# A change to a kernel

A Trainium2 kernel in Tile for eight cores. Each change is traced through the code before it is run; then its result is given, and at the end why.

## The inputs

From the reference program:

~~~python
kernel_name = 'mk_macaron_d2_jaxref_r8_5182d2'
~~~

The reference program's inputs, by name, type and shape, before any split over the cores:

~~~text
L0_attn_hidden_states: bfloat16 [2, 1024, 256]
L0_attn_Wq: bfloat16 [256, 256]
L0_attn_Wk: bfloat16 [256, 256]
L0_attn_Wv: bfloat16 [256, 256]
L0_attn_Wo: bfloat16 [256, 256]
L0_ffn_proj1: bfloat16 [1024, 256]
L0_ffn_proj1_bias: bfloat16 [1024]
L0_ffn_proj2: bfloat16 [256, 1024]
L0_ffn_proj2_bias: bfloat16 [256]
L0_ffn_gate_w: bfloat16 [256, 8]
L1_attn_Wq: bfloat16 [2048, 256]
L1_attn_Wk: bfloat16 [512, 256]
L1_attn_Wv: bfloat16 [512, 256]
L1_attn_Wo: bfloat16 [256, 2048]
L1_attn_bo: bfloat16 [256]
L1_ffn_W1: bfloat16 [6, 1024, 256]
L1_ffn_B1: bfloat16 [6, 1024]
L1_ffn_W2: bfloat16 [6, 256, 1024]
L1_ffn_B2: bfloat16 [6, 256]
L1_ffn_LN_G: bfloat16 [5, 256]
L1_ffn_LN_B: bfloat16 [5, 256]
~~~

## The kernel

This version passes the check below.

~~~python
import numpy as np
import ml_dtypes
from contextlib import ExitStack
from concourse import mybir, bass
from concourse.masks import make_identity
dt = mybir.dt
AF = mybir.ActivationFunctionType
ALU = mybir.AluOpType
AX = mybir.AxisListType
BF = dt.bfloat16
F32 = dt.float32
EPS = 1e-5
BETA = 0.5
LO, HI = 1e-20, 1e20
def input_shard_spec():
    return {}
def _tables():
    t = np.arange(8)[:, None] + 8 * np.arange(128)[None, :]
    p = np.arange(128)
    inv = 1.0 / (10000.0 ** (np.arange(0, 16, 2, dtype=np.float64) / 16.0))
    ang = t[:, None, :] * inv[p % 8][None, :, None]
    sgn = np.where(p % 16 < 8, -1.0, 1.0)[None, :, None]
    cs = np.concatenate([np.cos(ang), np.sin(ang) * sgn], axis=2).astype(np.float32)
    R, r = p // 16, p % 16
    q = np.arange(16)
    c = np.arange(8)
    m = (8 * r + R)[None, :, None] <= (8 * q[None, None, :] + c[:, None, None])
    neg = np.zeros((8, 128, 128), np.float32)
    for g in range(4):
        neg[:, 32 * g:32 * g + 16, :] = np.where(m, 0.0, -1e30).transpose(0, 2, 1)
    eye = np.tile((p[:, None] % 32 == q[None, :]).astype(np.float32), (8, 1, 4))
    hm = np.concatenate([p[:, None] // 16 == c[None, :], (p[:, None] // 16) % 2 == np.arange(2)[None, :]],
                        axis=1).astype(np.float32)
    key = (128 * np.arange(8)[:, None, None] + 8 * np.arange(16)[None, None, :]
           + np.arange(8)[None, :, None]).reshape(-1)
    full = (key[None, None, :] <= t[:, :, None]).astype(ml_dtypes.bfloat16)
    f32 = np.concatenate([cs, np.tile(hm, (8, 1, 1))], axis=2)
    eye1 = np.tile(np.repeat((p[:, None] == q[None, :]).astype(np.float32), 4, axis=1), (8, 1, 1))
    b16 = np.concatenate([neg, eye, eye1], axis=2).astype(ml_dtypes.bfloat16)
    tab = np.concatenate([f32, np.ascontiguousarray(b16).view(np.float32)], axis=2)
    return np.ascontiguousarray(tab), full
def kernel(tc, ins, outs):
    nc = tc.nc
    out = outs[0]
    V, S, G, T = nc.vector, nc.scalar, nc.gpsimd, nc.tensor
    tab_np, full_np = _tables()
    tab_d = nc.inline_tensor(tab_np, name="tables")
    full_d = nc.inline_tensor(full_np, name="full_mask")
    GRP = [list(range(8))]
    with tc.sbuf_pool(name="const", bufs=1) as cp, \
            tc.sbuf_pool(name="work", bufs=2) as wp, \
            tc.psum_pool(name="psum", bufs=1) as pp, \
            tc.manual_schedule(engines={mybir.EngineType.Pool, mybir.EngineType.PE, mybir.EngineType.SP,
                                        mybir.EngineType.Activation, mybir.EngineType.DVE}):
        ab = {"es": ExitStack()}
        def banks(nm):
            ab["es"].close()
            ab["es"] = ExitStack()
            ab["pool"] = ab["es"].enter_context(tc.psum_pool(name=nm, bufs=1))
        def A(shape):
            return ab["pool"].tile(shape, F32, name="A", tag="A", bufs=4)
        def A2():
            return ab["pool"].tile([128, 2, 512], F32, name="AA", tag="AA", bufs=2)
        banks("psA0")
        def Y(shape, dtype=F32):
            return pp.tile(shape, dtype, name="Y", tag="Y", bufs=2)
        def TP(shape, dtype=BF):
            return pp.tile(shape, dtype, name="T", tag="T", bufs=2)
        def W(shape, dtype, tag, bufs=2):
            return wp.tile(shape, dtype, name=tag, tag=tag, bufs=bufs)
        es0 = ExitStack()
        ap0 = es0.enter_context(tc.sbuf_pool(name="a0", bufs=1))
        pida = nc.scalar.partition_id()
        def wT(src, kt, cols, nm, pool=cp, eng=None):
            t_ = pool.tile([128, kt, cols], BF, name=nm)
            (eng or nc.sync).dma_start_transpose(out=t_[:], in_=src[:, :])
            return t_
        xb = ap0.tile([128, 2, 256], BF, name="xb")
        Xv = ins["L0_attn_hidden_states"].rearrange("b (p j) d -> j p b d", j=8)
        nc.scalar.dma_start(out=xb[:], in_=Xv[bass.ds(pida, 1)].rearrange("j p b d -> (j p) b d"))
        wz = ap0.tile([128, 512], BF, name="wz")
        V.memset(wz[:], 0.0)
        p1r = cp.tile([128, 1024], BF, name="p1r")
        V.memset(p1r[:], 0.0)
        nc.scalar.dma_start(out=p1r[0:1, :], in_=ins["L0_ffn_proj1_bias"].rearrange("(a p) -> a p", a=1))
        b2p = cp.tile([128, 256], BF, name="b2p")
        nc.scalar.dma_start(out=b2p[:], in_=ins["L0_ffn_proj2_bias"][:].partition_broadcast(128))
        tab = cp.tile([128, 394], F32, name="tab")
        nc.scalar.dma_start(out=tab[:], in_=tab_d[bass.ds(pida, 1)].rearrange("j p f -> (j p) f"))
        cs = tab[:, 0:256].rearrange("p (a f) -> p a f", a=2)
        hm = tab[:, 256:266]
        mneg = tab[:, 266:330].bitcast(BF)
        eye = tab[:, 330:362].bitcast(BF).rearrange("p (h q) -> p h q", q=16)
        eye1 = tab[:, 362:394].bitcast(BF)
        def table(func):
            S.preload_act_table(func)
        table(AF.Gelu)
        p1T = wT(ins["L0_ffn_proj1"], 2, 1024, "p1T")
        p2T = wT(ins["L0_ffn_proj2"], 8, 256, "p2T")
        vecg = ap0.tile([20, 128], BF, name="vecg")
        nc.sync.dma_start(out=vecg[0:10], in_=ins["L1_ffn_LN_G"].rearrange("n (a p) -> (n a) p", p=128))
        nc.sync.dma_start(out=vecg[10:20], in_=ins["L1_ffn_LN_B"].rearrange("n (a p) -> (n a) p", p=128))
        b1r = ap0.tile([128, 1024], BF, name="b1r")
        V.memset(b1r[:], 0.0)
        nc.sync.dma_start(out=b1r[0:6, :], in_=ins["L1_ffn_B1"][:, :])
        wkT = wT(ins["L0_attn_Wk"], 2, 256, "wkT", ap0)
        wvT = wT(ins["L0_attn_Wv"], 2, 256, "wvT", ap0)
        wqT = wT(ins["L0_attn_Wq"], 2, 256, "wqT", ap0)
        W1T = [wT(ins["L1_ffn_W1"][i], 2, 1024, f"W1T{i}") for i in range(2)]
        idn = cp.tile([128, 128], BF, name="idn")
        make_identity(nc, idn[:])
        nhalf = cp.tile([128, 1], F32, name="nhalf")
        G.memset(nhalf[:], -0.5)
        ones = cp.tile([128, 1], F32, name="ones")
        G.memset(ones[:], 1.0)
        stl = [cp.tile([128, 9], F32, name=f"st{k}") for k in range(4)]
        for k in range(4):
            V.memset(stl[k][:, 6:8], 0.0)
            V.memset(stl[k][:, 8:9], 256.0 * EPS)
        def warm(n, lhsT=None):
            for _ in range(n):
                T.matmul(out=A([128, 512])[:], lhsT=wz[:, 0:128] if lhsT is None else lhsT, rhs=wz[:],
                         start=True, stop=True)
        warm(13)
        onr = cp.tile([128, 128], BF, name="onr")
        V.memset(onr[:], 1.0)
        cnt = [0]
        x0 = [xb[:, 0, :], xb[:, 1, :]]
        xt = [[cp.tile([128, 256], F32, name=f"x{k}_{b}")[:] for b in range(2)] for k in range(3)]
        nh1 = [cp.tile([128, 256], BF, name=f"nh1_{b}") for b in range(2)]
        nb1 = [cp.tile([128, 256], BF, name=f"nb1_{b}") for b in range(2)]
        nbs = cp.tile([128, 256], BF, name="nbs")
        h1t = cp.tile([128, 8, 128], BF, name="h1t")
        def ln_stat(src):
            st = stl[cnt[0] % 4]
            cnt[0] += 1
            mv = W([128, 2], F32, "mv", 4)
            rs = W([128, 1], F32, "rs", 4)
            V.bn_stats(out=st[:, 0:6], in_=src)
            V.bn_aggr(out=mv[:], in_=st[:])
            G.tensor_tensor(out=rs[:], in0=mv[:, 1:2], in1=nhalf[:], op=ALU.pow)
            if GAP:
                GAP.pop(0)()
            return mv, rs
        def ln_norm(src, mv, rs, nh=None):
            if nh is None:
                nh = W([128, 256], BF, "nh", 4)
            V.tensor_scalar(out=nh[:], in0=src, scalar1=mv[:, 0:1], scalar2=rs[:],
                            op0=ALU.subtract, op1=ALU.mult)
            return nh
        def ln_hat(src, nh=None):
            return ln_norm(src, *ln_stat(src), nh)
        def to_T(nh, dst):
            evac(trans(nh), dst, None)
        def evac(tp, dst=None, off=BETA):
            if dst is None:
                dst = W([128, 2, 128], BF, "nT")[:]
            if off is None:
                V.tensor_copy(out=dst, in_=tp[:])
            else:
                V.tensor_scalar(out=dst, in0=tp[:], scalar1=off, scalar2=None, op0=ALU.add)
            return dst
        def trans(nh):
            tp = TP([128, 2, 128])
            for k in range(2):
                T.transpose(out=tp[:, k, :], in_=nh[:, k * 128:(k + 1) * 128], identity=idn[:])
            return tp
        def mm1(nT, w1, brow=None, hT=None, hook=None):
            if hT is None:
                hT = W([128, 8, 128], BF, "hT", 3)
            for half in range(2):
                ps = A([128, 4, 128])
                for j in range(4):
                    hc = half * 4 + j
                    hs = slice(hc * 128, (hc + 1) * 128)
                    for k in range(2):
                        T.matmul(out=ps[:, j, :], lhsT=w1[:, k, hs], rhs=nT[:, k, :],
                                 start=k == 0, stop=k == 1 and brow is None)
                    if brow is not None:
                        T.matmul(out=ps[:, j, :], lhsT=brow[:, hs], rhs=onr[:], start=False, stop=True)
                if half == 0 and hook is not None:
                    hook()
                for j in range(0, 4, 2):
                    S.activation(out=hT[:, 4 * half + j:4 * half + j + 2, :], in_=ps[:, j:j + 2, :], func=AF.Gelu)
            return hT
        def mm2a(hT, w2, nb):
            y = Y([128, 256])
            T.matmul(out=y[:], lhsT=idn[:], rhs=nb, start=True, stop=False)
            for hc in range(5):
                T.matmul(out=y[:], lhsT=hT[:, hc, :], rhs=w2[:, hc, :], start=False, stop=False)
            return y
        def mm2b(y, hT, w2):
            for hc in range(5, 8):
                T.matmul(out=y[:], lhsT=hT[:, hc, :], rhs=w2[:, hc, :], start=False, stop=hc == 7)
        st_ = [{}, {}]
        GAP = []
        def ready(t):
            d = st_[t]
            d["nT"] = evac(trans(d["nh"]), None, d["off"])
            if d.get("nbl") is not None:
                d.pop("nbl")()
        def half_step(t, w1, w2, post, other=None):
            d = st_[t]
            hT = mm1(d["nT"], w1, p1r if w1 is p1T else None)
            y = mm2a(hT, w2, d["nb"])
            if other is not None:
                other()
            mm2b(y, hT, w2)
            post(t, y)
        def post_mid(i, nh_out=None, nb_out=None):
            def f(t, y):
                d = st_[t]
                nh = ln_hat(y[:], None if nh_out is None else nh_out[t])
                nb = W([128, 256], BF, "nb", 4) if nb_out is None else nb_out[t]
                V.tensor_tensor(out=nb[:], in0=nh[:], in1=G_b[:, i, :], op=ALU.mult)
                d.update(nh=nh, nb=nb[:], off=BETA)
                add = lambda: V.tensor_tensor(out=nb[:], in0=nb[:], in1=LB1[:, i, :], op=ALU.add)
                if nb_out is None:
                    d["nbl"] = add
                else:
                    add()
            return f
        def start1(t, src, nh_out=None, nb_out=None):
            d = st_[t]
            nh = ln_hat(src, nh_out)
            nb = W([128, 256], BF, "nb", 4) if nb_out is None else nb_out
            V.tensor_tensor(out=nb[:], in0=nh[:], in1=B2_0[:], op=ALU.add)
            d.update(nh=nh, nb=nb[:], off=BETA)
        def resid(dst, src):
            def f(t, y):
                V.scalar_tensor_tensor(out=dst[t], in0=y[:], scalar=0.5, in1=src[t], op0=ALU.mult, op1=ALU.add)
            return f
        def then(f, g):
            def h(t, y):
                f(t, y)
                g(t)
            return h
        def start0(t, src):
            d = st_[t]
            d.update(nh=ln_hat(src), nb=b2p[:], off=None)
        def flag_sum(sums, n):
            ok = W([128, n], F32, "ok", 1)
            V.tensor_scalar(out=ok[:], in0=sums, scalar1=LO, scalar2=None, op0=ALU.is_gt)
            V.scalar_tensor_tensor(out=ok[:], in0=sums, scalar=HI, in1=ok[:], op0=ALU.is_lt, op1=ALU.mult)
            okr = W([128, 1], F32, "okr", 1)
            V.tensor_reduce(out=okr[:], in_=ok[:], axis=AX.X, op=ALU.add)
            return okr
        def flag_reduce(okr):
            f = TP([1, 1], F32)
            T.matmul(out=f[:], lhsT=okr[:], rhs=ones[:], start=True, stop=True)
            fi = W([1, 1], dt.int32, "fi", 1)
            V.tensor_copy(out=fi[:], in_=f[:])
            return fi
        def load_flag(fi, n):
            _, (v,) = nc.values_load_multi_w_load_instructions(
                fi[:], min_val=0, max_val=n * 128, skip_runtime_bounds_check_because="a count of n*128 flags")
            return v
        def safe_head(fp, scale, nd):
            sm, p, pt, qf, kf, vf = (fp[k] for k in ("sm", "p", "pt", "qf", "kf", "vf"))
            for half in range(2):
                ps = A([128, 512])
                sl = slice(half * 512, half * 512 + 512)
                T.matmul(out=ps[:], lhsT=qf, rhs=kf[:, sl], start=True, stop=True)
                V.tensor_tensor(out=sm[:, sl], in0=ps[:], in1=m01[:, sl], op=ALU.mult)
            V.tensor_tensor(out=sm, in0=sm, in1=fp["mneg"], op=ALU.add)
            mx = W([128, 1], F32, "mx", 1)
            V.tensor_reduce(out=mx[:], in_=sm, axis=AX.X, op=ALU.max)
            V.tensor_scalar(out=sm, in0=sm, scalar1=mx[:], scalar2=None, op0=ALU.subtract)
            S.activation(out=p, in_=sm, func=AF.Exp, scale=scale)
            for half in range(2):
                tp = TP([128, 4, 128])
                for j in range(4):
                    T.transpose(out=tp[:, j, :], in_=p[:, (half * 4 + j) * 128:(half * 4 + j + 1) * 128],
                                identity=idn[:])
                V.tensor_copy(out=pt[:, half * 4:half * 4 + 4, :], in_=tp[:])
            c = Y([128, nd + 1])
            for kb in range(8):
                T.matmul(out=c[:], lhsT=pt[:, kb, :], rhs=vf[:, kb, :], start=kb == 0, stop=kb == 7)
            rc = W([128, 1], F32, "rcf", 1)
            V.reciprocal(out=rc[:], in_=c[:, nd:nd + 1])
            return c, rc
        def scratch(t0, t1, t2, t3, nd):
            fp = {"sm": t0.bitcast(F32), "kf": t1[:, 0:1024], "mneg": t1[:, 1024:2048],
                  "p": t2[:, 0:1024], "pt": t2[:, 1024:2048].rearrange("p (k f) -> p k f", f=128),
                  "qf": t3[:, 0:128], "cf": t3[:, 128:256],
                  "vf": t3[:, 256:256 + 8 * (nd + 1)].rearrange("p (k f) -> p k f", k=8)}
            V.tensor_scalar(out=fp["mneg"], in0=m01[:], scalar1=1.0, scalar2=3e38,
                            op0=ALU.subtract, op1=ALU.mult)
            return fp
        ap = ap0
        KG = ap.tile([128, 2, 8, 2, 128], BF, name="KG")
        VG = ap.tile([128, 2, 8, 272], BF, name="VG")
        P0 = [ap.tile([128, 16, 128], BF, name=f"P0_{k}") for k in range(8)]
        va = [ap.tile([128, 16, 17], BF, name=f"va{b}") for b in range(2)]
        kT = [ap.tile([128, 2, 128], BF, name=f"kT{b}") for b in range(2)]
        nTa = [ap.tile([128, 2, 128], BF, name=f"nTa{b}") for b in range(2)]
        qe = ap.tile([128, 2, 2, 2, 128], BF, name="qe")
        KB = ap.tile([128, 2, 2, 8, 8, 16], BF, name="KB")
        sums0 = ap.tile([128, 2, 16], F32, name="sums0")
        ctx0 = ap.tile([128, 2, 256], BF, name="ctx0")
        wkR = ap.tile([128, 2, 256], BF, name="wkR")
        wqR = ap.tile([128, 2, 256], BF, name="wqR")
        for b in range(2):
            G.memset(va[b][:, :, 16:17], 1.0)
        for kb in range(1, 6):
            G.memset(P0[kb][:, :, 0:16 * kb], 0.0)
        xa = xt[0]
        def rot(dst, src, f=G.tensor_copy):
            d4 = dst[:].rearrange("p k (h t e) -> p (k h) t e", t=2, e=8)
            s4 = src[:].rearrange("p k (h t e) -> p (k h) t e", t=2, e=8)
            for tw in range(2):
                f(out=d4[:, :, tw, :], in_=s4[:, :, 1 - tw, :])
        gT = cp.tile([128, 2, 6], F32, name="gT")
        lT = cp.tile([128, 2, 6], F32, name="lT")
        Lm = ap0.tile([128, 12, 128], BF, name="Lm")
        sel = ap0.tile([128, 6, 128], BF, name="sel")
        def prep_vec():
            gps = TP([128, 20])
            T.transpose(out=gps[:], in_=vecg[:], identity=idn[:20, :20])
            V.memset(gT[:, :, 0:1], 1.0)
            V.memset(lT[:, :, 0:1], -1.0 / 256.0)
            for k in range(2):
                V.tensor_copy(out=gT[:, k, 1:6], in_=gps[:, k:10:2])
                V.scalar_tensor_tensor(out=lT[:, k, 1:6], in0=gps[:, 10 + k:20:2], scalar=1.0 / BETA,
                                       in1=gT[:, k, 1:6], op0=ALU.mult, op1=ALU.subtract)
            V.tensor_scalar(out=lT[:, :, 1:6], in0=lT[:, :, 1:6], scalar1=1.0 / 256.0, scalar2=None, op0=ALU.mult)
            V.tensor_copy(out=Lm[:], in_=lT[:].rearrange("p k n -> p (k n)").unsqueeze(2).to_broadcast([128, 12, 128]))
            V.tensor_scalar(out=sel[:], in0=idn[:, 0:6].unsqueeze(2).to_broadcast([128, 6, 128]),
                            scalar1=1.0 / (256.0 * BETA), scalar2=None, op0=ALU.mult)
        AS = [ap0.tile([128, 2, 512], BF, name=f"AS{i}") for i in range(2)]
        def prep_pe(i, half, alloc):
            sl = slice(half * 512, half * 512 + 512)
            aps = alloc()
            for k in range(2):
                T.matmul(out=aps[:], lhsT=Lm[:, 6 * k + i, :], rhs=W1T[i][:, k, sl], start=k == 0, stop=False)
                yield None
            T.matmul(out=aps[:], lhsT=sel[:, i, :], rhs=b1r[:, sl], start=False, stop=True)
            yield aps
        def prep_dv(i, half, src, ks=(0, 1)):
            sl = slice(half * 512, half * 512 + 512)
            for k in ks:
                V.scalar_tensor_tensor(out=W1T[i][:, k, sl], in0=W1T[i][:, k, sl], scalar=gT[:, k, i:i + 1],
                                       in1=src, op0=ALU.mult, op1=ALU.add)
        def prep_act(i, half, dst):
            for aps in prep_pe(i, half, lambda: A([128, 512])):
                pass
            S.copy(out=dst, in_=aps[:])
        def prep_all():
            for i in range(2, 5):
                for half in range(2):
                    for aps in prep_pe(i, half, lambda: TP([128, 512], F32)):
                        if aps is not None:
                            prep_dv(i, half, aps[:])
                        yield
        PIECES = prep_all()
        def pieces(n):
            for _ in range(n):
                next(PIECES, None)
        cosb = cs[:, 0, :].unsqueeze(1).to_broadcast([128, 2, 128])
        sinb = cs[:, 1, :].unsqueeze(1).to_broadcast([128, 2, 128])
        def rope_mm(w, wr, nT, ps):
            for i, ww in enumerate((w, wr)):
                for d in range(2):
                    for k in range(2):
                        T.matmul(out=ps[:, i * 2 + d, :], lhsT=ww[:, k, d * 128:(d + 1) * 128],
                                 rhs=nT[:, k, :], start=k == 0, stop=k == 1)
        def rope_dve(ps, dst):
            t1 = W([128, 2, 128], F32, "rt1")
            t2 = W([128, 2, 128], F32, "rt2")
            V.tensor_tensor(out=t1[:], in0=ps[:, 0:2, :], in1=cosb, op=ALU.mult)
            V.tensor_tensor(out=t2[:], in0=ps[:, 2:4, :], in1=sinb, op=ALU.mult)
            V.tensor_tensor(out=dst, in0=t1[:], in1=t2[:], op=ALU.add)
        fin = then(resid(xa, x0), lambda t: st_[t].update(nh=ln_hat(xa[t])))
        start0(0, x0[0])
        ready(0)
        warm(2)
        start0(1, x0[1])
        h0 = mm1(st_[0]["nT"], p1T, p1r)
        prep_vec()
        rot(wkR, wkT)
        y0 = mm2a(h0, p2T, b2p[:])
        ready(1)
        mm2b(y0, h0, p2T)
        fin(0, y0)
        h1 = mm1(st_[1]["nT"], p1T, p1r)
        rot(wqR, wqT, S.copy)
        table(AF.Exp)
        to_T(st_[0]["nh"], nTa[0][:])
        y1 = mm2a(h1, p2T, b2p[:])
        mm2b(y1, h1, p2T)
        V.scalar_tensor_tensor(out=xa[1], in0=y1[:], scalar=0.5, in1=x0[1], op0=ALU.mult, op1=ALU.add)
        lnx = ln_stat(xa[1])
        with tc.collective(replica_groups=GRP, shared_outs=[KG[:], VG[:]], sems=4) as cc:
            incs = []
            def send0(b):
                incs.append(cc.remote_dma_broadcast_einops(
                    KG[:, b], kT[b][:], remote_sem=cc.sems[2 * b], repeat="R p b f -> S p R b f"))
                n = 0
                for a in range(8):
                    n += cc.remote_dma_broadcast_einops(
                        VG[:, b, a, :], va[b][16 * a:16 * a + 16].rearrange("p h e -> p (h e)"),
                        remote_sem=cc.sems[2 * b + 1], repeat="R r f -> S (R r) f")
                incs.append(n)
            def kv0(b):
                ps = A([128, 4, 128])
                rope_mm(wkT, wkR, nTa[b], ps)
                pv = A([128, 256])[:]
                for k in range(2):
                    T.matmul(out=pv, lhsT=nTa[b][:, k, :], rhs=wvT[:, k, :], start=k == 0, stop=k == 1)
                S.copy(out=va[b][:, :, 0:16], in_=pv.rearrange("p (h e) -> p h e", e=16))
                rope_dve(ps, kT[b][:])
            def q0m(b):
                ps = A([128, 4, 128])
                rope_mm(wqT, wqR, nTa[b], ps)
                return ps
            def q0v(b, ps):
                q_ = W([128, 2, 128], BF, "q")
                rope_dve(ps, q_[:])
                for v_ in range(2):
                    V.tensor_scalar(out=qe[:, b, :, v_, :], in0=q_[:], scalar1=hm[:, 8 + v_:9 + v_], scalar2=None,
                                    op0=ALU.mult)
            kv0(0)
            send0(0)
            qp = q0m(0)
            prep_act(0, 0, AS[0][:, 0, :])
            to_T(ln_norm(xa[1], *lnx), nTa[1][:])
            q0v(0, qp)
            kv0(1)
            send0(1)
            prep_act(0, 1, AS[0][:, 1, :])
            qp1 = q0m(1)
            for half in range(2):
                prep_act(1, half, AS[1][:, half, :])
            warm(2)
            for kb in range(6, 8):
                G.memset(P0[kb][:, :, 0:16 * kb], 0.0)
            for b in range(2):
                cc.wait_inc(cc.sems[2 * b], incs[2 * b], acquire=[KG[:, b]])
                cc.wait_inc(cc.sems[2 * b + 1], incs[2 * b + 1], acquire=[VG[:, b]])
        m01 = cp.tile([128, 1024], BF, name="m01")
        pids = nc.sync.partition_id()
        W2T = []
        for i in range(2, 6):
            W1T.append(wT(ins["L1_ffn_W1"][i], 2, 1024, f"W1T{i}"))
        woT = wT(ins["L0_attn_Wo"], 2, 256, "woT", ap0)
        B2_b = ap0.tile([128, 6, 256], BF, name="B2_b")
        nc.sync.dma_start(out=B2_b[:], in_=ins["L1_ffn_B2"][:, :].partition_broadcast(128))
        G_b = cp.tile([128, 5, 256], BF, name="G_b")
        nc.sync.dma_start(out=G_b[:], in_=ins["L1_ffn_LN_G"][:, :].partition_broadcast(128))
        LB1 = cp.tile([128, 5, 256], BF, name="LB1")
        nc.sync.dma_start(out=LB1[:], in_=ins["L1_ffn_LN_B"][:, :].partition_broadcast(128))
        for i in range(6):
            W2T.append(wT(ins["L1_ffn_W2"][i], 8, 256, f"W2T{i}"))
        wk1 = wT(ins["L1_attn_Wk"], 2, 512, "wk1")
        wv1 = wT(ins["L1_attn_Wv"], 2, 512, "wv1")
        wq1 = wT(ins["L1_attn_Wq"], 2, 2048, "wq1")
        wo1 = wT(ins["L1_attn_Wo"], 16, 256, "wo1")
        nc.sync.dma_start(out=m01[:], in_=full_d[bass.ds(pids, 1)].rearrange("j p f -> (j p) f"))
        bo_b = cp.tile([128, 256], BF, name="bo_b")
        nc.sync.dma_start(out=bo_b[:], in_=ins["L1_attn_bo"][:].partition_broadcast(128))
        B2_0 = cp.tile([128, 256], BF, name="B2_0")
        xc, xd = xt[1], xt[2]
        def wo0(b, cT=None):
            if cT is None:
                cT = evac(trans(ctx0[:, b]), None, None)
            y = Y([128, 256])
            for k in range(2):
                T.matmul(out=y[:], lhsT=cT[:, k, :], rhs=woT[:, k, :], start=k == 0, stop=k == 1)
            V.tensor_tensor(out=xc[b], in0=y[:], in1=xa[b], op=ALU.add)
        SEQ = [(b, kbs) for b in range(2) for kbs in ((0,), (1,), (2,), (3,), (4, 5), (6, 7))]
        NS = len(SEQ)
        AT = {}
        def kb_copy(b):
            for d in range(2):
                V.tensor_copy(out=KB[:, b, d].rearrange("p k R r -> p R k r"),
                              in_=KG[:, b, :, d, :].rearrange("p R (k r) -> p R k r", r=16))
        def qk(s_, i):
            b, kbs = SEQ[s_]
            pa = AT[s_, i] = A2()
            off = 0
            for kb in kbs:
                n = 128 - 16 * kb
                for d in range(2):
                    for gi in range(2):
                        rows = slice(64 * i + 32 * gi, 64 * i + 32 * gi + 32)
                        T.matmul(out=pa[:, gi, off + 2 * d * n:off + 2 * d * n + 2 * n],
                                 lhsT=KB[rows, b, d, kb].rearrange("p R r -> p (R r)"),
                                 rhs=qe[rows, b, d, :, 16 * kb:128], start=d == 0 and off == 0, stop=False,
                                 skip_group_check=True)
                for gi in range(2):
                    rows = slice(64 * i + 32 * gi, 64 * i + 32 * gi + 32)
                    o_ = pa[:, gi, off:off + 4 * n].rearrange("p (h q) -> p h q", q=n)[:, :, 0:16]
                    T.matmul(out=o_, lhsT=mneg[rows, :], rhs=eye[rows], start=False, stop=True,
                             skip_group_check=True)
                off += 4 * n
            off = 0
            for kb in kbs:
                n = 128 - 16 * kb
                S.activation(out=P0[kb][:, 8 * i:8 * i + 8, 16 * kb:128].rearrange("p (g h) q -> p g h q", g=2),
                             in_=pa[:, :, off:off + 4 * n].rearrange("p g (h q) -> p g h q", q=n),
                             func=AF.Exp, scale=0.25)
                off += 4 * n
        def pv(s_, i):
            b, kbs = SEQ[s_]
            if kbs[0] == 0 and i == 0:
                AT[b] = Y([128, 512])
            C = AT[b]
            for kb in kbs:
                for hp in range(8 * i, 8 * i + 8):
                    h = hp % 4 // 2 * 8 + hp // 4 * 2 + hp % 2
                    T.matmul(out=C[:, 17 * h:17 * h + 17], lhsT=P0[kb][:, hp, :],
                             rhs=VG[:, b, kb, 17 * h:17 * h + 17],
                             start=(kb == 0 and hp == 0), stop=(kb == 7 and hp == 15), skip_group_check=True)
        def ctx_out(b):
            Cv = AT[b][:, 0:272].rearrange("p (h e) -> p h e", e=17)
            rc = sums0[:, b, :]
            V.reciprocal(out=rc, in_=Cv[:, :, 16])
            V.tensor_tensor(out=ctx0[:, b].rearrange("p (h e) -> p h e", e=16), in0=Cv[:, :, 0:16],
                            in1=rc.unsqueeze(2).to_broadcast([128, 16, 16]), op=ALU.mult)
        fin0 = then(resid(xd, xc), lambda t: start1(t, xd[t], nh1[t], nb1[t]))
        def front0(hook, mid, post):
            h0 = mm1(st_[0]["nT"], p1T, p1r, None, hook)
            mid()
            y0 = mm2a(h0, p2T, b2p[:])
            post()
            mm2b(y0, h0, p2T)
            fin0(0, y0)
            mm1(st_[1]["nT"], p1T, p1r, h1t)
        def tail0a():
            AT["c"] = evac(trans(ctx0[:, 0]), None, None)
        def tail0b():
            wo0(0, AT["c"])
            AT["ln"] = ln_stat(xc[0])
        def tail0c():
            st_[0].update(nh=ln_norm(xc[0], *AT["ln"]), nb=b2p[:], off=None)
        EXTRA = {(1, 1): lambda: kb_copy(1), (5, 1): lambda: ctx_out(0), (6, 0): tail0a, (6, 1): tail0b,
                 (7, 1): tail0c, (8, 1): lambda: ready(0)}
        NPC = (0, 0, 0, 0, 1, 1, 2, 2, 2, 1, 1, 0)
        kb_copy(0)
        q0v(1, qp1)
        banks("psB")
        qk(0, 0)
        qk(0, 1)
        for i in range(2):
            for half in range(2):
                prep_dv(i, half, AS[i][:, half, :])
        for s_ in range(NS):
            for i in range(2):
                if s_ + 1 < NS:
                    qk(s_ + 1, i)
                pv(s_, i)
                if (s_, i) in EXTRA:
                    EXTRA[s_, i]()
                pieces(NPC[s_])
        G.tensor_copy(out=B2_0[:], in_=B2_b[:, 0, :])
        G.tensor_tensor(out=LB1[:], in0=LB1[:], in1=B2_b[:, 1:6, :], op=ALU.add)
        banks("psA1")
        table(AF.Gelu)
        ctx_out(1)
        def tail1a():
            AT["c"] = evac(trans(ctx0[:, 1]), None, None)
        def tail1b():
            wo0(1, AT["c"])
            ln = ln_stat(xc[1])
            AT["ok"] = flag_sum(sums0[:].rearrange("p b h -> p (b h)"), 32)
            st_[1].update(nh=ln_norm(xc[1], *ln), nb=b2p[:], off=None)
        A5 = cp.tile([128, 2, 512], BF, name="A5")
        def tail1c():
            for half in range(2):
                prep_act(5, half, A5[:, half, :])
            ready(1)
            AT["fi"] = flag_reduce(AT["ok"])
        front0(tail1a, tail1b, tail1c)
        fi = AT["fi"]
        v = load_flag(fi, 32)
        with tc.If(v != 32 * 128, preferred_fallthrough_block=False):
            fp = scratch(*[P0[k][:].rearrange("p h q -> p (h q)") for k in range(4)], 16)
            with tc.For_i(0, 2) as lb:
                with tc.For_i(0, 2) as ld:
                    V.tensor_copy(out=fp["kf"], in_=KB[:, bass.ds(lb, 1), bass.ds(ld, 1)]
                                  .rearrange("p b d k R r -> p (b d k R r)"))
                    with tc.For_i(0, 8) as lh:
                        qv = [qe[:, bass.ds(lb, 1), bass.ds(ld, 1), v_, :].rearrange("p b d q -> p (b d q)")
                              for v_ in range(2)]
                        V.tensor_tensor(out=fp["qf"], in0=qv[0], in1=qv[1], op=ALU.add)
                        V.tensor_tensor(out=fp["qf"], in0=fp["qf"],
                                        in1=hm[:, bass.ds(lh, 1)].to_broadcast([128, 128]), op=ALU.mult)
                        V.tensor_copy(out=fp["vf"], in_=VG[:, bass.ds(lb, 1), :, bass.ds((ld * 8 + lh) * 17, 17)]
                                      .rearrange("p b k e -> p (b k) e"))
                        c, rcf = safe_head(fp, 0.25, 16)
                        V.tensor_scalar(out=ctx0[:, bass.ds(lb, 1), bass.ds((ld * 8 + lh) * 16, 16)]
                                        .rearrange("p b e -> p (b e)"), in0=c[:, 0:16],
                                        scalar1=rcf[:], scalar2=None, op0=ALU.mult)
            for b in range(2):
                wo0(b)
            start0(0, xc[0])
            ready(0)
            front0(None, lambda: start0(1, xc[1]), lambda: ready(1))
        es0.close()
        xe, xf = xt[0], xt[1]
        ap = cp
        es1 = ExitStack()
        ap = es1.enter_context(tc.sbuf_pool(name="a1", bufs=1))
        KG = ap.tile([128, 2, 8, 4, 128], BF, name="K1G")
        VG = ap.tile([128, 2, 8, 516], BF, name="V1G")
        RO, RS = [], []
        o = 0
        for kb in range(8):
            RO.append(o)
            RS.append(4 * (128 - 32 * (kb // 2)))
            o += RS[-1]
        NP = 3
        P1 = [ap.tile([128, o], BF, name=f"P1_{k}") for k in range(NP)]
        va = [ap.tile([128, 4, 129], BF, name=f"va1_{b}") for b in range(2)]
        nT2 = ap.tile([128, 2, 2, 128], BF, name="nT2")
        kT = [ap.tile([128, 4, 128], BF, name=f"k1T{b}") for b in range(2)]
        Q1 = ap.tile([128, 4, 2, 128, 4], BF, name="Q1")
        KB = ap.tile([128, 2, 4, 8, 8, 16], BF, name="KB1")
        sums1 = ap.tile([128, 8, 4], F32, name="sums1")
        cT1 = ap.tile([128, 4, 2, 128, 4], BF, name="cT1")
        def kv1(b):
            ps = A([128, 4, 128])
            for j in range(4):
                for k in range(2):
                    T.matmul(out=ps[:, j, :], lhsT=wk1[:, k, j * 128:(j + 1) * 128], rhs=nT2[:, k, b, :],
                             start=k == 0, stop=k == 1)
            V.tensor_copy(out=kT[b][:], in_=ps[:])
            pv = A([128, 4, 128])
            for k in range(2):
                T.matmul(out=pv[:], lhsT=nT2[:, k, b, :], rhs=wv1[:, k, :], start=k == 0, stop=k == 1)
            S.copy(out=va[b][:, :, 0:128], in_=pv[:])
        def q1(b, kv, eng):
            ps = A([128, 4, 128])
            for g in range(4):
                h = kv * 4 + g
                for k in range(2):
                    T.matmul(out=ps[:, g, :], lhsT=wq1[:, k, h * 128:(h + 1) * 128], rhs=nT2[:, k, b, :],
                             start=k == 0, stop=k == 1)
            eng(out=Q1[:, kv, b].rearrange("p q g -> p g q"), in_=ps[:])
        y1 = mm2a(h1t, p2T, b2p[:])
        ready(0)
        mm2b(y1, h1t, p2T)
        fin0(1, y1)
        with tc.collective(replica_groups=GRP, shared_outs=[KG[:], VG[:]], sems=4) as cc:
            incs = []
            def send1(b):
                incs.append(cc.remote_dma_broadcast_einops(
                    KG[:, b], kT[b][:], remote_sem=cc.sems[2 * b], repeat="R p b f -> S p R b f"))
                n = 0
                for a in range(8):
                    n += cc.remote_dma_broadcast_einops(
                        VG[:, b, a, :], va[b][16 * a:16 * a + 16].rearrange("p h e -> p (h e)"),
                        remote_sem=cc.sems[2 * b + 1], repeat="R r f -> S (R r) f")
                incs.append(n)
            for b in range(2):
                G.memset(va[b][:, :, 128:129], 1.0)
            for k in range(NP):
                for kb in range(1, 8, 2):
                    G.memset(P1[k][:, RO[kb]:RO[kb] + 64], 0.0)
            fin = then(resid(xe, xd), lambda t: st_[t].update(nh=ln_hat(xe[t])))
            for i in range(6):
                if i == 0:
                    GAP.extend(lambda h=h, k=k: prep_dv(5, h, A5[:, h, :], (k,)) for h in range(2) for k in range(2))
                pf = post_mid(i) if i < 5 else fin
                half_step(0, W1T[i], W2T[i], pf, lambda: ready(1))
                half_step(1, W1T[i], W2T[i], pf,
                          (lambda: ready(0)) if i < 5 else (lambda: to_T(st_[0]["nh"], nT2[:, :, 0, :])))
            table(AF.Exp)
            kv1(0)
            send1(0)
            q1(0, 0, S.copy)
            q1(0, 1, S.copy)
            to_T(st_[1]["nh"], nT2[:, :, 1, :])
            kv1(1)
            send1(1)
            q1(0, 2, S.copy)
            q1(0, 3, V.tensor_copy)
            q1(1, 0, S.copy)
            q1(1, 1, S.copy)
            for b in range(2):
                cc.wait_inc(cc.sems[2 * b], incs[2 * b], acquire=[KG[:, b]])
                cc.wait_inc(cc.sems[2 * b + 1], incs[2 * b + 1], acquire=[VG[:, b]])
        def wo1a(b, lo, hi, y=None):
            if y is None:
                y = Y([128, 256])
            for h in range(lo, hi):
                T.matmul(out=y[:], lhsT=cT1[:, h // 4, b, :, h % 4], rhs=wo1[:, h, :],
                         start=h == 0, stop=h == 15)
            return y
        def wo1f(b):
            xp = W([128, 256], F32, "xp")
            V.tensor_tensor(out=xp[:], in0=xe[b], in1=bo_b[:], op=ALU.add)
            y = wo1a(b, 0, 16)
            V.tensor_tensor(out=xf[b], in0=y[:], in1=xp[:], op=ALU.add)
        def kb1(u):
            b, kv = divmod(u, 4)
            V.tensor_copy(out=KB[:, b, kv].rearrange("p k R r -> p R k r"),
                          in_=KG[:, b, :, kv, :].rearrange("p R (k r) -> p R k r", r=16))
        def qk1(u, kb):
            b, kv = divmod(u, 4)
            n = 4 * (128 - 16 * kb)
            ps = A([128, 512])[:, 0:n]
            T.matmul(out=ps, lhsT=KB[:, b, kv, kb].rearrange("p R r -> p (R r)"),
                     rhs=Q1[:, kv, b, 16 * kb:128, :], start=True, stop=False, skip_group_check=True)
            T.matmul(out=ps[:, 0:64], lhsT=mneg, rhs=eye1, start=False, stop=True, skip_group_check=True)
            o = RO[kb] + 64 * (kb % 2)
            S.activation(out=P1[u % NP][:, o:o + n], in_=ps, func=AF.Exp)
        CT = {}
        def pv1(u, m, lo, hi):
            b, kv = divmod(u, 4)
            if m % 2 == 0 and lo == 0:
                CT[m // 2] = Y([128, 2, 129])
            C = CT[m // 2]
            for kb in range(lo, hi):
                o = RO[kb] + (m - kb // 2) * 128
                T.matmul(out=C[:, m % 2, :], lhsT=P1[u % NP][:, o:o + 128], rhs=VG[:, b, kb, 129 * kv:129 * kv + 129],
                         start=kb == 0, stop=kb == 2 * m + 1)
        def ev1(u, mm):
            if mm == 0:
                CT["x"] = W([128, 4, 128], BF, "ctx1")
            C = CT[mm]
            rc = sums1[:, u, 2 * mm:2 * mm + 2]
            V.reciprocal(out=rc, in_=C[:, :, 128])
            V.tensor_tensor(out=CT["x"][:, 2 * mm:2 * mm + 2, :], in0=C[:, :, 0:128],
                            in1=rc.unsqueeze(2).to_broadcast([128, 2, 128]), op=ALU.mult)
        def tr1(u, mm):
            b, kv = divmod(u, 4)
            if mm == 0:
                CT["t"] = TP([128, 4, 128])
            tp = CT["t"]
            for m in range(2 * mm, 2 * mm + 2):
                T.transpose(out=tp[:, m, :], in_=CT["x"][:, m, :], identity=idn[:])
            if mm == 1:
                V.tensor_copy(out=cT1[:, kv, b].rearrange("p q g -> p (q g)"),
                              in_=tp[:].rearrange("p m f -> p (m f)"))
        PV = {0: ((0, 0, 2),), 1: ((1, 0, 4),), 2: ((2, 0, 3),), 3: ((2, 3, 6),), 4: ((3, 0, 3),), 5: ((3, 3, 6),),
              6: ((3, 6, 8),), 7: ()}
        def step1(u, kb):
            if 0 <= u < 8:
                for a in PV[kb]:
                    pv1(u, *a)
                if kb == 1:
                    ev1(u, 0)
                if kb == 6:
                    ev1(u, 1)
                if kb == 5:
                    tr1(u, 0)
            if kb == 0 and 0 <= u - 1 < 8:
                tr1(u - 1, 1)
        kb1(0)
        for u in range(8):
            for kb in range(8):
                qk1(u, kb)
                step1(u - 1, kb)
                if kb == 2 and u + 1 < 8:
                    kb1(u + 1)
                if u == 0 and kb in (1, 3):
                    q1(1, 2 + kb // 2, V.tensor_copy)
                if u == 5 and kb == 3:
                    wo1f(0)
                if u == 6 and kb == 2:
                    start1(0, xf[0])
                if u == 7 and kb == 3:
                    ready(0)
        table(AF.Gelu)
        for kb in range(8):
            step1(7, kb)
        xp1 = W([128, 256], F32, "xp")
        V.tensor_tensor(out=xp1[:], in0=xe[1], in1=bo_b[:], op=ALU.add)
        yw = wo1a(1, 0, 12)
        step1(8, 0)
        h0 = mm1(st_[0]["nT"], W1T[0], None, None, lambda: wo1a(1, 12, 16, yw))
        def front1(mid, h0, post):
            mid()
            y0 = mm2a(h0, W2T[0], st_[0]["nb"])
            post()
            mm2b(y0, h0, W2T[0])
            post_mid(0, nh1, nb1)(0, y0)
            mm1(st_[1]["nT"], W1T[0], None, h1t)
        def mid1():
            V.tensor_tensor(out=xf[1], in0=yw[:], in1=xp1[:], op=ALU.add)
            ln = ln_stat(xf[1])
            AT["ok"] = flag_sum(sums1[:].rearrange("p b h -> p (b h)"), 32)
            nh = ln_norm(xf[1], *ln)
            V.tensor_tensor(out=nbs[:], in0=nh[:], in1=B2_0[:], op=ALU.add)
            st_[1].update(nh=nh, nb=nbs[:], off=BETA)
        def post1():
            ready(1)
            AT["fi"] = flag_reduce(AT["ok"])
        front1(mid1, h0, post1)
        fi = AT["fi"]
        v = load_flag(fi, 32)
        with tc.If(v != 32 * 128, preferred_fallthrough_block=False):
            fp = scratch(*[P1[k][:, 0:2048] for k in range(3)], KG[:, 0].rearrange("p a b c -> p (a b c)"), 128)
            with tc.For_i(0, 2) as lb:
                with tc.For_i(0, 4) as lk:
                    V.tensor_copy(out=fp["kf"], in_=KB[:, bass.ds(lb, 1), bass.ds(lk, 1)]
                                  .rearrange("p b d k R r -> p (b d k R r)"))
                    V.tensor_copy(out=fp["vf"], in_=VG[:, bass.ds(lb, 1), :, bass.ds(lk * 129, 129)]
                                  .rearrange("p b k e -> p (b k) e"))
                    with tc.For_i(0, 4) as lg:
                        V.tensor_copy(out=fp["qf"], in_=Q1[:, bass.ds(lk, 1), bass.ds(lb, 1), :, bass.ds(lg, 1)]
                                      .rearrange("p k b q g -> p (k b q g)"))
                        c, rcf = safe_head(fp, 1.0, 128)
                        V.tensor_scalar(out=fp["cf"], in0=c[:, 0:128], scalar1=rcf[:], scalar2=None, op0=ALU.mult)
                        tp = TP([128, 128])
                        T.transpose(out=tp[:], in_=fp["cf"], identity=idn[:])
                        V.tensor_copy(out=cT1[:, bass.ds(lk, 1), bass.ds(lb, 1), :, bass.ds(lg, 1)]
                                      .rearrange("p k b q g -> p (k b q g)"), in_=tp[:])
            for b in range(2):
                wo1f(b)
            start1(0, xf[0])
            ready(0)
            front1(lambda: start1(1, xf[1], None, nbs), mm1(st_[0]["nT"], W1T[0]), lambda: ready(1))
        es1.close()
        esf = ExitStack()
        fpool = esf.enter_context(tc.sbuf_pool(name="fin", bufs=1))
        ob = [fpool.tile([128, 256], BF, name=f"ob{b}") for b in range(2)]
        OG = [fpool.tile([128, 8, 256], BF, name=f"OG{b}") for b in range(2)]
        ov = out.rearrange("b (p j) d -> b p j d", j=8)
        with tc.collective(replica_groups=GRP, shared_outs=[OG[0][:], OG[1][:]], sems=2) as cc:
            y1 = mm2a(h1t, W2T[0], nbs[:])
            ready(0)
            mm2b(y1, h1t, W2T[0])
            post_mid(0)(1, y1)
            for i in range(1, 6):
                pf = post_mid(i) if i < 5 else resid([o_[:] for o_ in ob], xf)
                half_step(0, W1T[i], W2T[i], pf, lambda: ready(1))
                half_step(1, W1T[i], W2T[i], pf, (lambda: ready(0)) if i < 5 else None)
            for b in range(2):
                inc = cc.remote_dma_broadcast_einops(OG[b][:], ob[b][:], remote_sem=cc.sems[b],
                                                     repeat="R p f -> S p R f")
            for b in range(2):
                cc.wait_inc(cc.sems[b], inc, acquire=[OG[b][:]])
                (nc.sync if b == 0 else nc.scalar).dma_start(out=ov[b], in_=OG[b][:])
        esf.close()
        ab["es"].close()
~~~

## The check

Each version is built for the chip and then run in the instruction-level simulator with its race detector on. The run must end, and the outputs must be finite and agree with the reference within bounds. A version can fail by a data race, a semaphore race, a deadlock, NaN or inf, wrong values, a read of memory that it has not written, or a refusal by the build. The simulator fills memory that was never written with NaN and refuses most reads of bytes that still belong to an earlier tile. Tile gives a tile its slot at its first write; tiles of one tag take their slots in the order in which the code first writes them, while other ready work may be reordered; a deadlock over slots is found when the kernel is built. The race detector takes semaphore waits and drains, with what follows from them, as order. Queue order serves between TensorE's matmuls and transposes, except in the row-tile case below; on another engine it does not order a compute instruction's write after an earlier compute instruction's read, whatever the distance. It also counts as data races, when nothing orders them, two engines on one PSUM bank and 32-partition quadrant, reads included; two matmuls from different row tiles of one tiling mode into one bank and quadrant; and two Pool instructions in which different Q7 cores both read or both write the same 16 partitions, the cores being counted from each operand's start partition. A wait on an engine's compute instruction covers its earlier compute instructions. Most reads of SBUF or PSUM bytes last written under another tensor's name are refused, padding included.

## Change 1, to the kernel above

~~~diff
--- before.py
+++ after.py
@@ -220,9 +220,9 @@
                 else:
                     add()
             return f
-        def start1(t, src, nh_out=None, nb_out=None):
+        def start1(t, src, nh_out=None, nb_out=None, st=None):
             d = st_[t]
-            nh = ln_hat(src, nh_out)
+            nh = ln_norm(src, *(st or ln_stat(src)), nh_out)
             nb = W([128, 256], BF, "nb", 4) if nb_out is None else nb_out
             V.tensor_tensor(out=nb[:], in0=nh[:], in1=B2_0[:], op=ALU.add)
             d.update(nh=nh, nb=nb[:], off=BETA)
@@ -745,7 +745,7 @@
                     ev1(u, 1)
                 if kb == 5:
                     tr1(u, 0)
-            if kb == 0 and 0 <= u - 1 < 8:
+            if kb == 2 and 0 <= u - 1 < 7:
                 tr1(u - 1, 1)
         kb1(0)
         for u in range(8):
@@ -759,7 +759,9 @@
                 if u == 5 and kb == 3:
                     wo1f(0)
                 if u == 6 and kb == 2:
-                    start1(0, xf[0])
+                    AT["ln"] = ln_stat(xf[0])
+                if u == 6 and kb == 4:
+                    start1(0, xf[0], st=AT["ln"])
                 if u == 7 and kb == 3:
                     ready(0)
         table(AF.Gelu)
@@ -768,7 +770,7 @@
         xp1 = W([128, 256], F32, "xp")
         V.tensor_tensor(out=xp1[:], in0=xe[1], in1=bo_b[:], op=ALU.add)
         yw = wo1a(1, 0, 12)
-        step1(8, 0)
+        tr1(7, 1)
         h0 = mm1(st_[0]["nT"], W1T[0], None, None, lambda: wo1a(1, 12, 16, yw))
         def front1(mid, h0, post):
             mid()
~~~

### Trace

1. The diff, hunk by hunk.
 - `start1` gains `st=None` and calls `ln_norm(src, *(st or ln_stat(src)), nh_out)`. Tags touched: `mv`, `rs`, `nh`.
 - In `step1`, `tr1(u - 1, 1)` moves from `kb == 0` to `kb == 2`, with bound 7 instead of 8. It touches `CT["t"]` (PSUM tag T), `CT["x"]` (SBUF tag `ctx1`, 2 buffers) and `cT1`.
 - In the unit loop, u=6 kb=2 now does `ln_stat(xf[0])`, and kb=4 does `start1` with that result.
 - After the loop, `step1(8, 0)` becomes `tr1(7, 1)`.

2. `start1`. Does it still compute the same thing? `ln_hat` was `ln_norm(src, *ln_stat(src), nh)`. With `st=None` the new line is identical. With a tuple of two tiles, `st` is non-empty and therefore true, and the arguments land as `src, mv, rs, nh`. The other callers, `fin0`, the recovery's `start1(0, xf[0])` and the recovery lambda, pass at most four positional arguments. This closes.

3. The split LN for `xf[0]`. Tags `mv` and `rs` have 4 buffers, and no other `ln_stat` is issued between u=6 kb=2 and kb=4. `GAP` was filled with four entries at i=0 of the FFN loop and popped by the LN statistics there, so nothing is popped here. `AT["ln"]` is rewritten just before its use. `ready(0)` at u=7 kb=3 follows `start1`. This closes.

4. The order inside one attention step. The loop calls `step1(u - 1, kb)`; call its argument w. Among the printed calls for w are:
 - kb=1: `pv1(w,1,0,4)`, then `ev1(w, 0)`
 - kb=2: `pv1(w,2,0,3)`, then (new) `tr1(w - 1, 1)`
 - kb=5: `tr1(w, 0)`
 - kb=6: `ev1(w, 1)`

 Which tile does `tr1(w - 1, 1)` read? It does not take a tile by unit. It reads `CT["x"][:, m, :]` for m=2,3, and `ev1` with mm=0 runs `CT["x"] = W([128, 4, 128], BF, "ctx1")`. That rebinding happens at kb=1 of w, before kb=2. Before the change, kb=0 preceded it.

5. First trips by hand.
 - w=0: kb=1 binds tile X0 (first slot) and writes m=0,1. kb=2: u-1=-1, so there is no call. kb=5: `tr1(0,0)` binds T0 and transposes X0 m=0,1. kb=6: `ev1(0,1)` writes X0 m=2,3.
 - w=1: kb=1 binds X1 (second slot) and writes only `[:, 0:2, :]`. kb=2: `tr1(0,1)` takes `tp = CT["t"]` = T0, correctly, but transposes `CT["x"]` = X1 at m=2,3.

 Who writes X1 m=2,3? Only `ev1(1, 1)`, at kb=6, later in the code. Could the scheduler move that write ahead of the read? Dependencies follow code order, so the write at kb=6 must wait for this earlier read. The bytes read were therefore not written under X1's name. X0 m=2,3 is never transposed.

6. Middle trip, w=2. X2 takes the slot X0 held and writes m=0,1 at kb=1. `tr1(1,1)` reads X2 m=2,3, whose bytes were last written as X0 by `ev1(0,1)`. That is a read of bytes that still belong to an earlier tile. The same holds up to w=7 with `tr1(6,1)`.

7. Could the mixed state block instead? X0's accessors now end with `ev1(0,1)`, so its slot is free for X2. T0 is bound at w=0 kb=5 and evacuated at w=1 kb=2, before T1 is bound at kb=5. No wait cycle appears.

8. The last trip. `tr1(7, 1)` runs after `step1(7, 7)`, when `CT["x"]` is X7, fully written, and `CT["t"]` is T7. `wo1a(1, 0, 12)` reads `cT1` kv 0 to 2, units 4 to 6, and `tr1(6,1)` precedes it. The hook's heads 12 to 15 follow `tr1(7,1)`. `wo1f(0)` at u=5 kb=3 follows `step1(4,2)`, hence `tr1(3,1)`. The positions are sound; only the tile read is wrong.

9. Weighing. The fault is certain on every schedule: `tr1(0,1)` reads the half of X1 that nothing has filled, and from w=2 the same read meets an earlier tile's old bytes. NaN in `cT1` could follow from the first read, and stale values would follow were the reads allowed, but both are consequences of the unwritten read. No race or deadlock was found ahead of it. The forecast is a refused read of unwritten or foreign tile data.

Verdict before the run: it reads memory that it has not written, or goes out of bounds (chance of passing: 2 in 100).

### Result

The version produced NaN or inf.

~~~text
concourse.bass_interp.WorkerFailure: Worker process crashed during simulation: 1 (exit code 1), 2 (exit code 1), 3 (exit code 1), 4 (exit code 1), 5 (exit code 1), 6 (exit code 1), 7 (exit code 1)
Worker 1 raised bass_rust.NonfiniteError: T_2319 has 32768 nan elements, 50%
(The other workers' errors are in this exception's `raised`, and on stderr.)
~~~

## Trying a fix

Step 5 found it. `T_2319` is a [128, 4, 128] tile of 65536 elements; its 32768 NaN elements are 128 partitions times m=2,3 times 128, the half transposed from unfilled X1. The context tile must be looked up by unit in both `ev1` and `tr1`.

~~~diff
--- before.py
+++ after.py
@@ -718,9 +718,9 @@
         def ev1(u, mm):
             if mm == 0:
-                CT["x"] = W([128, 4, 128], BF, "ctx1")
+                CT["x", u] = W([128, 4, 128], BF, "ctx1")
             C = CT[mm]
             rc = sums1[:, u, 2 * mm:2 * mm + 2]
             V.reciprocal(out=rc, in_=C[:, :, 128])
-            V.tensor_tensor(out=CT["x"][:, 2 * mm:2 * mm + 2, :], in0=C[:, :, 0:128],
+            V.tensor_tensor(out=CT["x", u][:, 2 * mm:2 * mm + 2, :], in0=C[:, :, 0:128],
                             in1=rc.unsqueeze(2).to_broadcast([128, 2, 128]), op=ALU.mult)
         def tr1(u, mm):
@@ -730,5 +730,5 @@
             tp = CT["t"]
             for m in range(2 * mm, 2 * mm + 2):
-                T.transpose(out=tp[:, m, :], in_=CT["x"][:, m, :], identity=idn[:])
+                T.transpose(out=tp[:, m, :], in_=CT["x", u][:, m, :], identity=idn[:])
             if mm == 1:
                 V.tensor_copy(out=cT1[:, kv, b].rearrange("p q g -> p (q g)"),
~~~

Each delayed transpose now reads the tile that `ev1` filled for its own unit. Two `ctx1` buffers suffice: unit w starts its tile at kb=1 while w-1 is read until kb=2, and w-2 ended one unit earlier. `CT["t"]` is rebound only at kb=5, after the delayed evacuation. The patch adds no tile or space. The remaining risk is a second fault in the moved LN or tail, and none is visible there. Chance of passing: 94 in 100.

The patched version passed the check.

The run confirms that keying by unit is enough for change 1 to pass with its later transposes and split LN kept; it was not run on a chip. The patch cures the fault and gives up no overlap or part of the change. `CT["t"]` still has no unit in its key and needs none here, since it is rebound at kb=5, after its use at kb=2. No run tested the LN hunks alone.

## Why change 1 failed

The rule comes from the code: a name looked up in shared state gives the tile bound last, and `tr1` picks its source by the dictionary entry, not by its argument `u`. Before the change, the call at kb=0 preceded the rebinding at kb=1, and that order alone protected the lookup.

A chip would be harmed (not run): `cT1` would receive leftover bytes, from `u` = 2 of `step1` on unit `u - 2`'s context in place of unit `u - 1`'s, and the `sums1` flags would not notice.

The trace in hindsight. The cause was reached; the form of the failure was misjudged. Steps 4 and 5 decided it.

Step 9 is false at "a refused read of unwritten or foreign tile data": the run let the unwritten read through as NaN and stopped on NaN in a T tile. The step expected NaN in `cT1` only as a consequence that "could follow"; NaN was the failure reported, and in the tile that `cT1` is copied from. The failing run did not report on step 6's reads for the later units, so it leaves them untested.

The patched version passed with the counts of steps 3 and 8 unchanged: four `mv` and `rs` buffers, units 4 to 6 for `wo1a(1, 0, 12)`, and `tr1(3,1)` before `wo1f(0)`.

To carry over. When a call is moved later in a software pipeline, check every name it looks up in shared state, here `CT["x"]`, for a rebinding by the next unit between the old place and the new one.
